# Ordering of the three-part bf16 split of q and k on GpSimd and ScalarE, with its DRAM restacking path

A Trainium2 kernel in raw Bass, reviewed for correctness before it was run.

## The reference

~~~python
import numpy as np
import jax
import jax.numpy as jnp
def _softmax(x, axis=-1):
    return jax.nn.softmax(x, axis=axis)
def _gelu(x):
    return jax.nn.gelu(x, approximate=True)
def _silu(x):
    return jax.nn.silu(x)
def _sigmoid(x):
    return jax.nn.sigmoid(x)
def _layernorm(x, axis=-1, eps=1e-05):
    m = jnp.mean(x, axis=axis, keepdims=True)
    v = jnp.var(x, axis=axis, keepdims=True)
    return (x - m) / jnp.sqrt(v + eps)
def _scatter_add(tgt, idx, src, axis=0):
    return tgt.at[idx].add(src)
def _segment_sum(src, seg, n):
    return jax.ops.segment_sum(src, seg, n)
kernel_name = 'mk_adaln_d1_jaxref_r8_4039b0'
def setup_inputs(seed: int=0):
    np.random.seed(seed)
    _w = jnp.asarray
    def _L0_attn_setup():
        import jax, jax.numpy as jnp
        import numpy as np
        EMBED_DIM = 128
        NUM_HEADS = 16
        HEAD_DIM = EMBED_DIM // NUM_HEADS
        KERNEL_SIZE = 64
        B, L = (2, 256)
        key = jax.random.key(seed)
        ks = jax.random.split(key, 6)
        x = jax.random.normal(ks[0], (B, L, EMBED_DIM), dtype=jnp.float32)
        qkv_w = jax.random.normal(ks[1], (EMBED_DIM, 3 * EMBED_DIM), dtype=jnp.float32) / np.sqrt(EMBED_DIM)
        qkv_b = jnp.zeros((3 * EMBED_DIM,), dtype=jnp.float32)
        out_w = jax.random.normal(ks[2], (EMBED_DIM, EMBED_DIM), dtype=jnp.float32) / np.sqrt(EMBED_DIM)
        out_b = jnp.zeros((EMBED_DIM,), dtype=jnp.float32)
        proj = jax.random.normal(ks[3], (NUM_HEADS, HEAD_DIM, KERNEL_SIZE), dtype=jnp.float32) / np.sqrt(HEAD_DIM)
        return {'x': x, 'qkv_w': qkv_w, 'qkv_b': qkv_b, 'out_w': out_w, 'out_b': out_b, 'proj': proj}
    _L0_attn_in = _L0_attn_setup()
    def _L0_ffn_setup():
        import jax, jax.numpy as jnp
        import numpy as np
        D_MODEL = 128
        D_FF = 512
        NUM_EXPERTS = 8
        key = jax.random.key(seed)
        ks = jax.random.split(key, 8)
        scale_in = 1.0 / np.sqrt(D_MODEL)
        scale_ff = 1.0 / np.sqrt(D_FF)
        x = jax.random.normal(ks[0], (4, 256, D_MODEL), dtype=jnp.float32)
        gate_w = jax.random.uniform(ks[1], (NUM_EXPERTS, D_MODEL), jnp.float32, -scale_in, scale_in)
        gate_b = jax.random.uniform(ks[2], (NUM_EXPERTS,), jnp.float32, -scale_in, scale_in)
        expert_bias = jnp.zeros((NUM_EXPERTS,), dtype=jnp.float32)
        w1 = jax.random.uniform(ks[3], (NUM_EXPERTS, D_MODEL, D_FF), jnp.float32, -scale_in, scale_in)
        b1 = jax.random.uniform(ks[4], (NUM_EXPERTS, D_FF), jnp.float32, -scale_in, scale_in)
        w2 = jax.random.uniform(ks[5], (NUM_EXPERTS, D_FF, D_MODEL), jnp.float32, -scale_ff, scale_ff)
        b2 = jax.random.uniform(ks[6], (NUM_EXPERTS, D_MODEL), jnp.float32, -scale_ff, scale_ff)
        return {'x': x, 'gate_w': gate_w, 'gate_b': gate_b, 'expert_bias': expert_bias, 'w1': w1, 'b1': b1, 'w2': w2, 'b2': b2}
    _L0_ffn_in = _L0_ffn_setup()
    _L0_c = _w((lambda *s: np.random.randn(*s).astype(np.float32) * 0.05)(8, 128))
    _L0_wmod = _w((lambda *s: np.random.randn(*s).astype(np.float32) * 0.05)(128, 6 * 128) * 128 ** (-0.5))
    _d = {'L0_attn_x': _L0_attn_in['x'], 'L0_attn_qkv_w': _L0_attn_in['qkv_w'], 'L0_attn_qkv_b': _L0_attn_in['qkv_b'], 'L0_attn_out_w': _L0_attn_in['out_w'], 'L0_attn_out_b': _L0_attn_in['out_b'], 'L0_attn_proj': _L0_attn_in['proj'], 'L0_ffn_gate_w': _L0_ffn_in['gate_w'], 'L0_ffn_gate_b': _L0_ffn_in['gate_b'], 'L0_ffn_expert_bias': _L0_ffn_in['expert_bias'], 'L0_ffn_w1': _L0_ffn_in['w1'], 'L0_ffn_b1': _L0_ffn_in['b1'], 'L0_ffn_w2': _L0_ffn_in['w2'], 'L0_ffn_b2': _L0_ffn_in['b2'], 'L0_c': _L0_c, 'L0_wmod': _L0_wmod}
    _x0 = _d['L0_attn_x']
    _d['L0_attn_x'] = jax.random.normal(jax.random.fold_in(jax.random.key(seed), 1), (8, 1024, 128), dtype=_x0.dtype)
    del _x0
    return _d
def reference(L0_attn_x, L0_attn_qkv_w, L0_attn_qkv_b, L0_attn_out_w, L0_attn_out_b, L0_attn_proj, L0_ffn_gate_w, L0_ffn_gate_b, L0_ffn_expert_bias, L0_ffn_w1, L0_ffn_b1, L0_ffn_w2, L0_ffn_b2, L0_c, L0_wmod):
    def _L0_attn_ref(x, qkv_w, qkv_b, out_w, out_b, proj):
        import jax, jax.numpy as jnp
        import numpy as np
        EMBED_DIM = 128
        NUM_HEADS = 16
        HEAD_DIM = EMBED_DIM // NUM_HEADS
        KERNEL_SIZE = 64
        B, L = (2, 256)
        Bn, Ln, E = x.shape
        H, D, M = proj.shape
        qkv = x @ qkv_w + qkv_b
        q, k, v = jnp.split(qkv, 3, axis=-1)
        q = q.reshape(Bn, Ln, H, D).transpose(0, 2, 1, 3)
        k = k.reshape(Bn, Ln, H, D).transpose(0, 2, 1, 3)
        v = v.reshape(Bn, Ln, H, D).transpose(0, 2, 1, 3)
        q_prime = jax.nn.relu(jnp.einsum('bhld,hdm->bhlm', q, proj))
        k_prime = jax.nn.relu(jnp.einsum('bhld,hdm->bhlm', k, proj))
        kv_prod = jnp.einsum('bhlm,bhld->bhlmd', k_prime, v)
        kv_cumsum = jnp.cumsum(kv_prod, axis=2)
        context = jnp.einsum('bhlm,bhlmd->bhld', q_prime, kv_cumsum)
        k_cumsum = jnp.cumsum(k_prime, axis=2)
        norm = jnp.einsum('bhlm,bhlm->bhl', q_prime, k_cumsum)
        out = context / (norm[..., None] + 1e-06)
        out = out.transpose(0, 2, 1, 3).reshape(Bn, Ln, E)
        return out @ out_w + out_b
    def _L0_ffn_ref(x, gate_w, gate_b, expert_bias, w1, b1, w2, b2):
        import jax, jax.numpy as jnp
        import numpy as np
        D_MODEL = 128
        D_FF = 512
        NUM_EXPERTS = 8
        gate_logits = jnp.einsum('bsd,ed->bse', x, gate_w) + gate_b + expert_bias
        top_idx = jnp.argmax(gate_logits, axis=-1)
        out = jnp.zeros_like(x)
        for e in range(NUM_EXPERTS):
            mask = (top_idx == e)[..., None].astype(x.dtype)
            h = jax.nn.relu(jnp.einsum('bsd,df->bsf', x, w1[e]) + b1[e])
            y = jnp.einsum('bsf,fd->bsd', h, w2[e]) + b2[e]
            out = out + mask * y
        return out
    x = L0_attn_x
    mod = (_silu(L0_c) @ L0_wmod).reshape(L0_c.shape[0], 6, 1, -1)
    sa, ca, ga, sb, cb, gb = (mod[:, 0], mod[:, 1], mod[:, 2], mod[:, 3], mod[:, 4], mod[:, 5])
    ga = (2 * (ga >= 0) - 1) * jnp.maximum(jnp.abs(ga), 0.25)
    gb = (2 * (gb >= 0) - 1) * jnp.maximum(jnp.abs(gb), 0.25)
    h = _layernorm(x, axis=-1) * (1 + ca) + sa
    x = x + ga * _L0_attn_ref(h, L0_attn_qkv_w, L0_attn_qkv_b, L0_attn_out_w, L0_attn_out_b, L0_attn_proj)
    h = _layernorm(x, axis=-1) * (1 + cb) + sb
    x = x + gb * _L0_ffn_ref(h, L0_ffn_gate_w, L0_ffn_gate_b, L0_ffn_expert_bias, L0_ffn_w1, L0_ffn_b1, L0_ffn_w2, L0_ffn_b2)
    return x
_drawn_inputs = setup_inputs
def setup_inputs(seed=0):
    import zlib
    import numpy as np
    out = dict(_drawn_inputs(seed))
    spreads = {'L0_attn_qkv_b': (0.0, 0.1),
     'L0_attn_out_b': (0.0, 0.304),
     'L0_ffn_expert_bias': (0.0, 0.1)}
    factors = {'L0_attn_proj': 5.68, 'L0_ffn_gate_b': 2.97, 'L0_ffn_b1': 8.0, 'L0_ffn_b2': 8.0}
    for name, (base, spread) in spreads.items():
        noise = np.random.default_rng([zlib.crc32(name.encode()), seed]).standard_normal(out[name].shape)
        drawn = base * np.exp(spread * noise) if base else spread * noise
        out[name] = jnp.asarray(drawn.astype(out[name].dtype))
    for name, factor in factors.items():
        out[name] = (out[name] * factor).astype(out[name].dtype)
    return out
~~~

## The kernel before

This version failed with a data race:

~~~text
RaceCondition: Single-core race (core 0)
WRITE(split_r) without proper synchronization with prior op READ(split_r) which is Pool instruction #30, but this WRITE is only synchronized with Pool instructions through #29.
Prior Instruction I-758 :  PL TensorTensor wait:S[split_act]>=2 out=[dt.bfloat16@parts0_set+512:[[768, 128], [1, 256]]] in=[dt.float32@split_r_set:[[256, 128], [1, 256]], dt.bfloat16@parts0_set+256:[[768, 128], [1, 256]]] op=AluOpType.subtract  update:S[split_pool]++1
Current Instruction I-763 :  PL TensorTensor wait:S[split_act]>=3 out=[dt.float32@split_r_set:[[256, 128], [1, 256]]] in=[dt.float32@qkT_set+256:[[512, 128], [1, 256]], dt.bfloat16@parts1_set:[[768, 128], [1, 256]]] op=AluOpType.subtract  update:S[split_pool]++1
~~~

Parts that the change does not touch are left out, as marked.

~~~python
from contextlib import ExitStack
import concourse.bass as bass
from concourse import mybir
P = 128
BATCH, SEQ, E = 8, 1024, 128
HEADS, HD, FEAT = 16, 8, 64
EXPERTS, DFF = 8, 512
TOKENS = BATCH * SEQ
TILES = TOKENS // P
UNROLL = 4
GROUPS = TILES // UNROLL
PER_BATCH = SEQ // P
PAIRS = HEADS // 2
HW = HD + 1
VW = 224
FW = 96
PARTS = 3
ROWS2 = 2 * HD
SLOT_A, SLOT_W = (0, 1, 2, 0, 1, 0), (0, 0, 0, 1, 1, 2)
STACK = len(SLOT_A) * ROWS2
SW = 96
REGION = TOKENS + P
RW = 400
COL_X, COL_G, COL_ID = E, 2 * E, 3 * E
FTILES = TILES + EXPERTS
FUNROLL = 8
NOWHERE = 16384.0
EPS_LN, EPS_NORM = 1e-5, 1e-6
BIG = 3.0e38
# ... lines 30 to 33 left out
ALU = mybir.AluOpType
ACT = mybir.ActivationFunctionType
AX = mybir.AxisListType
# ... lines 37 to 40 left out
def adaln_block(nc, x, qkv_w, qkv_b, out_w, out_b, proj, gate_w, gate_b, expert_bias, w1, b1, w2, b2, c, wmod, out):
    ctx = ExitStack()
    with ctx:
        def sb(name, shape, dt=F32):
            return ctx.enter_context(nc.sbuf_tensor(name, shape, dt))
        def pb(name, shape):
            return ctx.enter_context(nc.psum_tensor(name, shape, F32))
        def sem(name):
            return ctx.enter_context(nc.semaphore(name))
        parts_dram = nc.dram_tensor("parts_dram", [2, PAIRS, PARTS, ROWS2, 2 * P], BF16).ap()
        dispatch = nc.dram_tensor("dispatch", [EXPERTS * REGION, RW], F32).ap()
# ... lines 52 to 106 left out
        wmod_sb = kf[1][:, 0:6 * E]
        mod_raw = kf[0][0:BATCH, 0:6 * E].rearrange("p (k e) -> p k e", k=6)
        mod_tmp = scoresT[0:BATCH, 0:6, :].rearrange("p (a b) e -> p a b e", a=3)
        proj_f, proj_sum = q_blk[0][0:STACK, :, 0, :], q_blk[1][0:STACK, :, 0, :]
        state = [sb(f"state{k}", [P, SW]) for k in range(2)]
        o_sb = [sb(f"o_sb{k}", [P, 4 * P]) for k in range(2)]
        den, o_n, onT = sb("den", [P, 2, HEADS]), sb("o_n", [P, HEADS, HD]), sb("onT", [P, P])
        xg = sb("xg", [P, 4, E])
        stats2, mv2, std2, xn2 = sb("stats2", [P, 6]), sb("mv2", [P, 2]), sb("std2", [P, 2]), sb("xn2", [P, E])
        h_tmp = sb("h_tmp", [P, E])
        stage = [sb(f"stage{k}", [P, RW]) for k in range(4)]
        h2T = sb("h2T", [P, P])
        logits, top, score, best = sb("logits", [P, EXPERTS]), sb("top", [P, 1]), sb("score", [P, EXPERTS]), sb("best", [P, 1])
        onehot = sb("onehot", [P, EXPERTS], BF16)
        pos, pos_m, slot = sb("pos", [P, EXPERTS]), sb("pos_m", [P, EXPERTS]), sb("slot", [P, 1])
        slot_i = [sb(f"slot_i{k}", [P, 1], U32) for k in range(4)]
        filled = sb("filled", [P, EXPERTS])
        n_f, n_i, n_s = sb("n_f", [P, EXPERTS]), sb("n_i", [P, EXPERTS], I32), sb("n_s", [P, EXPERTS], I32)
        n_t, t_begin, t_end, t_off = (sb(n, [P, EXPERTS]) for n in ("n_t", "t_begin", "t_end", "t_off"))
        ee = sb("ee", [P, EXPERTS, EXPERTS])
        sel_a, sel_b, sel = (q_blk[0][:, :, :, :].rearrange("p j h t -> p (j h t)")[:, k * 640:k * 640 + FTILES * EXPERTS]
                             .rearrange("p (j e) -> p j e", e=EXPERTS) for k in range(3))
        valid, rows_f, exps_f, nowhere = (sb(n, [P, FTILES]) for n in ("valid", "rows_f", "exps_f", "nowhere"))
        rows_a, rows_b = sb("rows_a", [P, FTILES]), sb("rows_b", [P, FTILES])
        rows_i, exps_i = sb("rows_i", [P, FTILES], I32), sb("exps_i", [P, FTILES], I32)
        pad_at = sb("pad_at", [P, EXPERTS], U32)
        xt = [sb(f"xt{k}", [P, RW]) for k in range(4)]
        spare = q_blk[1][:, :, :, :].rearrange("p j h t -> p (j h t)")
        xt += [spare[:, k * RW:(k + 1) * RW] for k in range(FUNROLL - 4)]
        xtT = sb("xtT", [P, 2, P])
        hid, hidT = (scoresT[:, 8 * w:8 * w + 8, :].rearrange("p (k c) t -> p k (c t)", k=2) for w in range(2))
        y1, y2 = sb("y1", [P, 2, E]), sb("y2", [P, 2, E])
        res = [kfT[:, k, :] for k in range(FUNROLL)]
        res_i = [sb(f"res_i{k}", [P, 1], U32) for k in range(FUNROLL)]
        ring = pb("ring", [P, 4, 512])
        o_ps = pb("o_ps", [P, 512])
        f_ps = pb("f_ps", [P, 2, 512])
        m_ps = pb("m_ps", [P, 512])
        s = {n: sem(n) for n in (
            "waited", "weights_in", "proj_in", "split_act", "split_pool", "parts_out", "stack0", "stack1", "ffn_weights_in", "pool_consts", "dve_setup", "pe_setup", "act_setup", "pool_setup",
            "x_in0", "x_in1", "x_in2", "x_in3", "ln1_steps", "std1_done", "xT_ready", "hT_done", "qkv_ready",
            "qk_done", "v_done", "s_ready", "s_masked", "q_ready", "q_lo_done", "q_hi_done", "k_ready", "k_done",
            "kf_ready", "kf_done", "o_ready", "o_copied", "f_ready", "state_steps", "oT_ready", "norm_steps",
            "onT_ready", "onT_done", "proj_ready", "ln2_steps", "std2_done", "xg_done", "h_steps", "payload_done",
            "h2T_ready", "h2T_done", "gate_ready", "gate_steps", "rank_ready", "rank_steps",
            "scat0", "scat1", "scat2", "scat3", "pads_out", "table_steps",
            *(f"xt{k}" for k in range(FUNROLL)), "xtT_ready", "xtT_done", "hid_ready", "hid_done", "hidT_ready",
            "hidT_done", "y_ready", "y_steps", "res_done", "res_i_done", *(f"out{k}" for k in range(FUNROLL)))}
        stacked = [s[f"stack{k}"] for k in range(2)]
        x_loaded = [s[f"x_in{k}"] for k in range(4)]
        scattered = [s[f"scat{k}"] for k in range(4)]
        xt_loaded = [s[f"xt{k}"] for k in range(FUNROLL)]
        stored = [s[f"out{k}"] for k in range(FUNROLL)]
        N_W, N_PROJ = 11, 2 * len(SLOT_A)
        N_FFN_LOADS = 3 + EXPERTS
        SETUP_ZERO = 2
        SETUP_SILU, SETUP_CT, SETUP_ROWS = 43, 45, 57
        SETUP_DONE = SETUP_ROWS + 2 + 3 * BATCH + 4
        PADS_KNOWN, TABLES_DONE = 1, 22
        x_t = x.rearrange("b (n p) e -> (b n) p e", p=P).rearrange("t p e -> (t p) e")
        out_rows = out.rearrange("b s e -> (b s) e")
        def steps(engine, body, first, last):
            lo, hi = 1, GROUPS - 1
            for n in range(first, lo * UNROLL):
                body(n, n // UNROLL, n % UNROLL, lambda k, n=n: 0 <= n + k < TILES)
            with engine.Fori(lo, hi) as i:
                for u in range(UNROLL):
                    body(i * UNROLL + u, i, u, lambda k: True)
            for n in range(hi * UNROLL, last + 1):
                body(n, n // UNROLL, n % UNROLL, lambda k, n=n: 0 <= n + k < TILES)
        def ffn_steps(engine, body):
            last = FTILES // FUNROLL - 1
            for m in range(-2, FUNROLL):
                body(m, m // FUNROLL, m % FUNROLL, lambda k, m=m: 0 <= m + k < FTILES)
            with engine.Fori(1, last) as i:
                for u in range(FUNROLL):
                    body(i * FUNROLL + u, i, u, lambda k: True)
            for m in range(last * FUNROLL, FTILES + 1):
                body(m, m // FUNROLL, m % FUNROLL, lambda k, m=m: 0 <= m + k < FTILES)
        def y_ps(k):
            return o_ps[:, 0:E] if k == 0 else f_ps[:, 0, 0:E]
        def turn2(n, gr, u):
            return n // 2 + 1 if isinstance(n, int) else 2 * gr + u // 2 + 1
        def settled(eng):
            eng.sem_inc(s["waited"], 1)
        FIRST, LAST = -3, TILES + 2
        block = ctx.enter_context(nc.Block())
        @block.sync
        def _(sp):
            def load(dst, src, signal):
                sp.dma_start(dst, src).then_inc(s[signal], 16)
            load(c_sb[:, :], c, "weights_in")
            load(wmod_sb[:, :], wmod, "weights_in")
            load(wqkv_sb[:, :], qkv_w, "weights_in")
            load(wo_sb[:, :], out_w, "weights_in")
            load(gw_nat[:, :], gate_w, "weights_in")
            load(vb_row[:, :], qkv_b[2 * E:3 * E][None, :].to_broadcast([P, E]), "weights_in")
            load(ob_row[:, :], out_b[None, :].to_broadcast([P, E]), "weights_in")
            load(gb_row[:, :], gate_b[None, :].to_broadcast([P, EXPERTS]), "weights_in")
            load(eb_row[:, :], expert_bias[None, :].to_broadcast([P, EXPERTS]), "weights_in")
            with nc.allow_non_contiguous_dma(reason="bias columns"):
                load(qb_col[:, :], qkv_b[0:E][:, None], "weights_in")
                load(kb_col[:, :], qkv_b[E:2 * E][:, None], "weights_in")
            for t in range(4):
                sp.dma_start(x_in[t][:, :], x_t[t * P:(t + 1) * P, :]).then_inc(x_loaded[t], 16)
            sp.wait_ge(s["dve_setup"], SETUP_ZERO)
            for k in range(len(SLOT_A)):
                for h in range(2):
                    load(proj_f[k * ROWS2 + h * HD:k * ROWS2 + (h + 1) * HD, :, h * FEAT:(h + 1) * FEAT],
                         proj.rearrange("(j h) d m -> h d j m", h=2)[h], "proj_in")
            load(w1_sb[:, :, :], w1.rearrange("e d f -> d e f"), "ffn_weights_in")
            for e in range(EXPERTS):
                load(w2_sb[:, e, :].rearrange("p (c d) -> p c d", c=DFF // P),
                     w2[e, :, :].rearrange("(c p) d -> p c d", p=P), "ffn_weights_in")
            load(b1_row[:, :, :], b1.rearrange("e f -> (e f)")[None, :].to_broadcast([P, EXPERTS * DFF])
                 .rearrange("p (e f) -> p e f", e=EXPERTS), "ffn_weights_in")
            load(b2_row[:, :, :], b2.rearrange("e f -> (e f)")[None, :].to_broadcast([P, EXPERTS * E])
                 .rearrange("p (e f) -> p e f", e=EXPERTS), "ffn_weights_in")
            def step(n, gr, u, exists):
                t_now = n + 4
                if exists(4) and not (isinstance(n, int) and t_now < 4):
                    sp.wait_ge(s["ln1_steps"], 4 * n + 4)
                    settled(sp)
                    sp.wait_ge(s["xg_done"], n + 1)
                    settled(sp)
                    sp.dma_start(x_in[u][:, :], x_t[bass.ds(t_now * P, P), :]).then_inc(x_loaded[u], 16)
                if exists(2):
                    t, par = n + 2, u % 2
                    wait(sp, stacked[par], turn2(n, gr, u) * 48)
                    sp.wait_ge(s["split_pool"], 2 * t + 2)
                    for k in range(PARTS):
                        sp.dma_start(parts_dram[par, :, k, :, :],
                                     parts[par][:, k, :, :].rearrange("p q t -> p (q t)")).then_inc(s["parts_out"], 16)
                    settled(sp)
                    sp.wait_ge(s["parts_out"], 48 * t + 48)
                    settled(sp)
                    wait(sp, s["kf_ready"], 2 * n + 2)
                    for rows, first in ((3, 0), (2, 3), (1, 5)):
                        sp.dma_start(stack[par][first * ROWS2:(first + rows) * ROWS2, :, :, :].rearrange("p j q t -> p j (q t)"),
                                     parts_dram[par, :, 0:rows, :, :].rearrange("j k r c -> (k r) j c")).then_inc(stacked[par], 16)
            steps(sp, step, FIRST, LAST)
            sp.wait_ge(s["table_steps"], TABLES_DONE)
            for k in range(4):
                sp.wait_ge(scattered[k], 16 * GROUPS)
            sp.wait_ge(s["pads_out"], 16 * EXPERTS)
            def load_rows(j, u):
                settled(sp)
                at = sp.value_load(rows_i[0:1, bass.ds(j, 1)], min_val=0, max_val=EXPERTS * REGION - P)
                sp.dma_start(xt[u][:, :], dispatch[bass.ds(at, P), :]).then_inc(xt_loaded[u], 16)
            for u in range(FUNROLL):
                load_rows(u, u)
            with sp.Fori(1, FTILES // FUNROLL) as i:
                for u in range(FUNROLL):
                    sp.wait_ge(s["res_done"], (i - 1) * FUNROLL + u + 1)
                    settled(sp)
                    load_rows(i * FUNROLL + u, u)
        @block.gpsimd
        def _(pool):
            g = nc.gpsimd
            g.memset(slot_of_part[:, :], 1.0).then_inc(s["pool_consts"], 1)
            g.memset(ident[:, :], 0.0).then_inc(s["pool_consts"], 1)
            g.memset(causal[:, :], 1.0).then_inc(s["pool_consts"], 1)
            g.memset(earlier[:, :], 1.0).then_inc(s["pool_consts"], 1)
            g.memset(batch_sel[:, :, :], 0.0).then_inc(s["pool_consts"], 1)
            g.memset(before[:, :, :], 1.0).then_inc(s["pool_consts"], 1)
            g.memset(ones[:, :], 1.0).then_inc(s["pool_consts"], 1)
            pool.wait_ge(s["pool_consts"], 7)
            for k, (first, end) in enumerate(((0, 48), (48, 80), (80, 96))):
                g.affine_select(out=slot_of_part[:, k:k + 1], in_=slot_of_part[:, k:k + 1], compare_op=ALU.is_ge, fill=0.0,
                                base=-first, pattern=[[0, 1]], channel_multiplier=1).then_inc(s["pool_consts"], 1)
                pool.wait_ge(s["pool_consts"], 8 + 2 * k)
                g.affine_select(out=slot_of_part[:, k:k + 1], in_=slot_of_part[:, k:k + 1], compare_op=ALU.is_gt, fill=0.0,
                                base=end, pattern=[[0, 1]], channel_multiplier=-1).then_inc(s["pool_consts"], 1)
            g.affine_select(out=ident[:, :], in_=ident[:, :], compare_op=ALU.not_equal, fill=1.0, base=0,
                            pattern=[[-1, P]], channel_multiplier=1).then_inc(s["pool_consts"], 1)
            g.affine_select(out=causal[:, :], in_=causal[:, :], compare_op=ALU.is_ge, fill=0.0, base=0,
                            pattern=[[1, P]], channel_multiplier=-1).then_inc(s["pool_consts"], 1)
            g.affine_select(out=earlier[:, :], in_=earlier[:, :], compare_op=ALU.is_gt, fill=0.0, base=0,
                            pattern=[[1, P]], channel_multiplier=-1).then_inc(s["pool_consts"], 1)
            g.affine_select(out=batch_sel[:, :, :], in_=batch_sel[:, :, :], compare_op=ALU.not_equal, fill=1.0,
                            base=0, pattern=[[-1, BATCH], [0, P]], channel_multiplier=1).then_inc(s["pool_consts"], 1)
            g.affine_select(out=before[:, :, :], in_=before[:, :, :], compare_op=ALU.is_gt, fill=0.0, base=0,
                            pattern=[[1, EXPERTS], [-1, EXPERTS]], channel_multiplier=0).then_inc(s["pool_consts"], 1)
            g.iota(iota_i[:, 0:FTILES], pattern=[[1, FTILES]], base=0, channel_multiplier=0).then_inc(s["pool_consts"], 1)
            g.iota(iota_i[:, 80:88], pattern=[[-1, EXPERTS]], base=EXPERTS, channel_multiplier=0).then_inc(s["pool_consts"], 1)
            g.iota(iota_i[:, 88:96], pattern=[[REGION, EXPERTS]], base=0, channel_multiplier=0).then_inc(s["pool_consts"], 1)
            g.iota(iota_i[:, 96:97], pattern=[[1, 1]], base=0, channel_multiplier=1).then_inc(s["pool_consts"], 1)
            g.iota(iota_i[:, 128:128 + TILES], pattern=[[P, TILES]], base=0, channel_multiplier=1).then_inc(s["pool_consts"], 1)
            pool.wait_ge(s["dve_setup"], SETUP_DONE)
            def step(n, gr, u, exists):
                def grp(k):
                    return gr + (u + k) // 4
                if exists(1):
                    t, k = n + 1, (u + 1) % 4
                    pool.wait_ge(x_loaded[k], 16 * (grp(1) + 1))
                    wait(pool, s["ln2_steps"], 5 * (n - 3) + 1)
                    settled(pool)
                    g.tensor_tensor(xg[:, k, :], x_in[k][:, :], ob_g[:, grp(1), :], ALU.add).then_inc(s["xg_done"], 1)
                if exists(2):
                    t, par = n + 2, u % 2
                    pool.wait_ge(s["split_act"], 2 * t + 1)
                    g.tensor_tensor(split_r[:, :, :], qkT[:, par, :, :], parts[par][:, 0, :, :],
                                    ALU.subtract).then_inc(s["split_pool"], 1)
                    pool.wait_ge(s["split_act"], 2 * t + 2)
                    g.tensor_tensor(parts[par][:, 2, :, :], split_r[:, :, :], parts[par][:, 1, :, :],
                                    ALU.subtract).then_inc(s["split_pool"], 1)
                if exists(-1):
                    t, k = n - 1, (u - 1) % 4
                    wait(pool, scattered[k], 16 * grp(-1))
                    settled(pool)
                    g.tensor_copy(stage[k][:, COL_G:COL_G + E], mod_bc[:, grp(-1), 2, :]).then_inc(s["payload_done"], 1)
                    g.tensor_copy(stage[k][:, COL_ID:COL_ID + 1], token_no[:, bass.ds(t, 1)]).then_inc(s["payload_done"], 1)
                    wait(pool, s["h_steps"], 2 * t)
                    pool.wait_ge(s["ln2_steps"], 5 * t + 5)
                    settled(pool)
                    g.tensor_tensor(h_tmp[:, :], xn2[:, :], mod_bc[:, grp(-1), 1, :], ALU.mult).then_inc(s["h_steps"], 1)
                    pool.wait_ge(s["h_steps"], 2 * t + 1)
                    settled(pool)
                    g.tensor_tensor(stage[k][:, 0:E], h_tmp[:, :], mod_bc[:, grp(-1), 0, :],
                                    ALU.add).then_inc(s["h_steps"], 1)
                if exists(-3):
                    t, k = n - 3, (u - 3) % 4
                    pool.wait_ge(s["rank_steps"], 4 * t + 4)
                    pool.wait_ge(s["h_steps"], 2 * t + 2)
                    pool.wait_ge(s["payload_done"], 2 * t + 2)
                    pool.wait_ge(s["ln2_steps"], 5 * t + 1)
                    settled(pool)
                    g.indirect_dma_start(out=dispatch[:, :], out_offset=bass.IndirectOffsetOnAxis(ap=slot_i[k][:, 0:1], axis=0),
                                         in_=stage[k][:, :], in_offset=None).then_inc(scattered[k], 16)
            steps(pool, step, FIRST, LAST)
            pool.wait_ge(s["table_steps"], PADS_KNOWN)
            for e in range(EXPERTS):
                g.indirect_dma_start(out=dispatch[:, :], out_offset=bass.IndirectOffsetOnAxis(ap=pad_at[:, e:e + 1], axis=0),
                                     in_=pad_rows[:, :], in_offset=None).then_inc(s["pads_out"], 16)
            def finish(j, u, i):
                wait(pool, stored[u], 16 * i)
                pool.wait_ge(s["y_steps"], 3 * j + 3)
                g.tensor_tensor(res[u][:, :], y2[:, u % 2, :], xt[u][:, COL_X:COL_X + E], ALU.add).then_inc(s["res_done"], 1)
                pool.wait_ge(s["res_done"], j + 1)
                settled(pool)
                g.indirect_dma_start(out=out_rows, out_offset=bass.IndirectOffsetOnAxis(ap=res_i[u][:, 0:1], axis=0),
                                     in_=res[u][:, :], in_offset=None, bounds_check=TOKENS - 1,
                                     oob_is_err=False).then_inc(stored[u], 16)
            for u in range(FUNROLL):
                finish(u, u, 0)
            with pool.Fori(1, FTILES // FUNROLL) as i:
                for u in range(FUNROLL):
                    finish(i * FUNROLL + u, u, i)
            for u in range(FUNROLL):
                pool.wait_ge(stored[u], 16 * (FTILES // FUNROLL))
        @block.scalar
        def _(act):
            a = nc.scalar
            act.wait_ge(s["weights_in"], 16 * N_W)
            a.activation(c_tmp[:, 0, :], c_sb[:, :], ACT.Exp, scale=-1.0).then_inc(s["act_setup"], 1)
            def step(n, gr, u, exists):
                def grp(k):
                    return gr + (u + k) // 4
                if exists(2):
                    t = n + 2
                    act.wait_ge(s["xT_ready"], t + 1)
                    wait(act, s["qkv_ready"], t)
                    b2_ = grp(2)
                    settled(act)
                    a.activation(hT[:, :], m_ps[:, 0:P], ACT.Identity, scale=caT_g(b2_),
                                 bias=saT_g(b2_)).then_inc(s["hT_done"], 1)
                    act.wait_ge(s["qkv_ready"], t + 1)
                    wait(act, s["split_pool"], 2 * n + 1)
                    a.activation(qkT[:, u % 2, 0, :], m_ps[:, 0:P], ACT.Identity, bias=qb_col[:, 0:1]).then_inc(s["qk_done"], 1)
                    a.activation(qkT[:, u % 2, 1, :], m_ps[:, P:2 * P], ACT.Identity, bias=kb_col[:, 0:1]).then_inc(s["qk_done"], 1)
                if exists(3):
                    act.wait_ge(s["ln1_steps"], 4 * (n + 3) + 2)
                    a.activation(std1[:, 0:1], mv1[:, 1:2], ACT.Sqrt, bias=eps_ln[:, 0:1]).then_inc(s["std1_done"], 1)
                if exists(2):
                    t, par = n + 2, u % 2
                    wait(act, s["parts_out"], 48 * n + 48)
                    act.wait_ge(s["qk_done"], 2 * t + 2)
                    a.activation(parts[par][:, 0, :, :], qkT[:, par, :, :], ACT.Copy).then_inc(s["split_act"], 1)
                    act.wait_ge(s["split_pool"], 2 * t + 1)
                    a.activation(parts[par][:, 1, :, :], split_r[:, :, :], ACT.Copy).then_inc(s["split_act"], 1)
                base = 2 * (u + 1)
                if exists(1):
                    t, par = n + 1, (u + 1) % 2
                    wait(act, s["o_ready"], n + 1 - 1)
                    for h in range(2):
                        act.wait_ge(s["q_ready"], 2 * t + h + 1)
                        a.activation(q_blk[par][0:64, 4 * h:4 * h + 4, 0, :],
                                     ring[0:64, (base + 4 + h) % 4, :].rearrange("p (j t) -> p j t", j=4),
                                     ACT.Relu).then_inc(s["q_lo_done"], 1)
                if exists(-1):
                    act.wait_ge(s["onT_ready"], n)
                    wait(act, s["proj_ready"], n - 1)
                    a.activation(onT[:, :], m_ps[:, 0:P], ACT.Copy).then_inc(s["onT_done"], 1)
                if exists(1):
                    t = n + 1
                    wait(act, s["s_ready"], 4 * n + 4)
                    for h in range(2):
                        act.wait_ge(s["k_ready"], 2 * t + h + 1)
                        a.activation(kfT[:, 4 * h:4 * h + 4, :],
                                     ring[:, (base + 6 + h) % 4, :].rearrange("p (j t) -> p j t", j=4),
                                     ACT.Relu).then_inc(s["k_done"], 1)
                if exists(-1):
                    act.wait_ge(s["ln2_steps"], 5 * (n - 1) + 3)
                    a.activation(std2[:, 0:1], mv2[:, 1:2], ACT.Sqrt, bias=eps_ln[:, 0:1]).then_inc(s["std2_done"], 1)
                if exists(-2):
                    act.wait_ge(s["h2T_ready"], n - 1)
                    wait(act, s["gate_ready"], n - 2)
                    a.activation(h2T[:, :], m_ps[:, 0:P], ACT.Copy).then_inc(s["h2T_done"], 1)
                if exists(1):
                    t, par = n + 1, (u + 1) % 2
                    wait(act, s["f_ready"], n + 1 - 1)
                    for h in range(2):
                        act.wait_ge(s["kf_ready"], 2 * t + h + 1)
                        a.activation(kf[par][:, 512 * h:512 * h + 512], ring[:, (base + 8 + h) % 4, :],
                                     ACT.Relu).then_inc(s["kf_done"], 1)
            def caT_g(i):
                return caT[:, :, :].rearrange("p b k -> p (b k)")[:, bass.ds(i, 1)]
            def saT_g(i):
                return saT[:, :, :].rearrange("p b k -> p (b k)")[:, bass.ds(i, 1)]
            act.wait_ge(s["dve_setup"], SETUP_DONE)
            steps(act, step, FIRST, LAST)
            def ffn(m, gr, u, exists):
                if exists(2):
                    act.wait_ge(s["xtT_ready"], m + 3)
                    wait(act, s["hid_ready"], m + 1)
                    a.activation(xtT[:, u % 2, :], m_ps[:, 0:P], ACT.Copy).then_inc(s["xtT_done"], 1)
                if exists(0):
                    act.wait_ge(s["hidT_ready"], m + 1)
                    wait(act, s["y_ready"], m - 1)
                    a.activation(hidT[:, u % 2, :], ring[:, 2 + u % 2, :], ACT.Relu).then_inc(s["hidT_done"], 1)
            ffn_steps(act, ffn)
        @block.vector
        def _(dve):
            v = nc.vector
            count = [0]
            def setup(ins, chained=True):
                count[0] += 1
                ins.then_inc(s["dve_setup"], 1)
                if chained:
                    dve.wait_ge(s["dve_setup"], count[0])
            for k in range(2):
                setup(v.memset(q_blk[k][:, :, :, :], 0.0), False)
            for k in range(2):
                setup(v.memset(state[k][:, :], 0.0), False)
            for k in range(4):
                setup(v.memset(vaug[k][:, 0:HEADS * HW], 1.0), False)
                setup(v.memset(vaug[k][:, HEADS * HW:VW], 0.0), False)
                setup(v.memset(stage[k][:, COL_ID:RW], 0.0), False)
            setup(v.memset(eps_ln[:, :], EPS_LN), False)
            setup(v.memset(pad_rows[:, :], 0.0), False)
            setup(v.memset(lim_hi[:, :], BIG), False)
            setup(v.memset(lim_lo[:, :], -BIG))
            setup(v.memset(pad_rows[:, COL_ID:COL_ID + 1], float(TOKENS)), False)
            setup(v.memset(lim_hi[:, 0:GROUPS:2], 0.0), False)
            setup(v.memset(lim_lo[:, 0:GROUPS:2], 0.0))
            dve.wait_ge(s["pool_consts"], 23)
            setup(v.tensor_copy(tile_no[:, :], iota_i[:, 0:FTILES]), False)
            setup(v.tensor_copy(expert_no[:, :], iota_i[:, 0:EXPERTS]), False)
            setup(v.tensor_copy(expert_rank[:, :], iota_i[:, 80:88]), False)
            setup(v.tensor_copy(region_at[:, :], iota_i[:, 88:96]), False)
            setup(v.tensor_copy(filled[:, :], iota_i[:, 88:96]), False)
            setup(v.tensor_copy(row_no[:, :], iota_i[:, 96:97]), False)
            setup(v.tensor_copy(token_no[:, :], iota_i[:, 128:128 + TILES]), False)
            dve.wait_ge(s["proj_in"], 16 * N_PROJ)
            setup(v.tensor_copy(proj_st[:, :, :], proj_f))
            setup(v.tensor_tensor(proj_f, proj_f, proj_st[:, :, :], ALU.subtract), False)
            setup(v.tensor_scalar(proj_sum, proj_st[:, :, :], slot_of_part[:, 0:1], None, ALU.mult))
            for k in (1, 2):
                setup(v.tensor_copy(proj_st[:, :, :], proj_f))
                if k == 1:
                    setup(v.tensor_tensor(proj_f, proj_f, proj_st[:, :, :], ALU.subtract), False)
                setup(v.scalar_tensor_tensor(out=proj_sum, in0=proj_st[:, :, :], scalar=slot_of_part[:, k:k + 1],
                                             in1=proj_sum, op0=ALU.mult, op1=ALU.add))
            setup(v.tensor_copy(proj_st[:, :, :], proj_sum))
            dve.wait_ge(s["act_setup"], 1)
            setup(v.tensor_tensor(gbias[:, :], gb_row[:, :], eb_row[:, :], ALU.add), False)
            setup(v.tensor_scalar(c_tmp[:, 1, :], c_tmp[:, 0, :], 1.0, None, ALU.add))
            setup(v.reciprocal(c_tmp[:, 2, :], c_tmp[:, 1, :]))
            setup(v.tensor_tensor(c_sb[:, :], c_sb[:, :], c_tmp[:, 2, :], ALU.mult))
            assert count[0] == SETUP_SILU, count[0]
            dve.wait_ge(s["pe_setup"], 2)
            setup(v.tensor_copy(cT[:, :], m_ps[:, 0:BATCH]), False)
            setup(v.tensor_copy(gwT[:, :], m_ps[:, 8:8 + EXPERTS]))
            assert count[0] == SETUP_CT, count[0]
            dve.wait_ge(s["pe_setup"], 4)
            setup(v.tensor_copy(mod_raw[:, 0:3, :], ring[0:BATCH, 0, 0:384].rearrange("p (k e) -> p k e", k=3)), False)
            setup(v.tensor_copy(mod_raw[:, 3:6, :], ring[0:BATCH, 1, 0:384].rearrange("p (k e) -> p k e", k=3)))
            gates = mod_raw[:, 2:6:3, :]
            setup(v.tensor_scalar(mod_tmp[:, 0, :, :], gates, -1.0, None, ALU.mult))
            setup(v.tensor_tensor(mod_tmp[:, 1, :, :], mod_tmp[:, 0, :, :], gates, ALU.max))
            setup(v.tensor_scalar(mod_tmp[:, 0, :, :], mod_tmp[:, 1, :, :], 0.25, None, ALU.max))
            setup(v.tensor_scalar(mod_tmp[:, 1, :, :], gates, 0.0, 2.0, ALU.is_ge, ALU.mult))
            setup(v.tensor_scalar(mod_tmp[:, 2, :, :], mod_tmp[:, 1, :, :], -1.0, None, ALU.add))
            setup(v.tensor_tensor(mod_rows[:, 0:4:3, :], mod_tmp[:, 0, :, :], mod_tmp[:, 2, :, :], ALU.mult), False)
            setup(v.tensor_copy(mod_rows[:, 1, :], mod_raw[:, 3, :]), False)
            setup(v.tensor_scalar(mod_rows[:, 2, :], mod_raw[:, 4, :], 1.0, None, ALU.add), False)
            setup(v.tensor_copy(mod_rows[:, 4, :], mod_raw[:, 0, :]), False)
            setup(v.tensor_scalar(mod_rows[:, 5, :], mod_raw[:, 1, :], 1.0, None, ALU.add))
            assert count[0] == SETUP_ROWS, count[0]
            dve.wait_ge(s["pe_setup"], 5)
            setup(v.tensor_copy(saT[:, :, :], m_ps[:, 16:24][:, :, None].to_broadcast([P, BATCH, 2])), False)
# ... lines 508 to 706 left out
        def _(pe):
# ... lines 708 to 725 left out
            USES = [("xT", 2, [("hT_done", 1, 1)]),
# ... lines 727 to 888 left out
_INS = ["L0_attn_x", "L0_attn_qkv_w", "L0_attn_qkv_b", "L0_attn_out_w", "L0_attn_out_b", "L0_attn_proj",
        "L0_ffn_gate_w", "L0_ffn_gate_b", "L0_ffn_expert_bias", "L0_ffn_w1", "L0_ffn_b1", "L0_ffn_w2", "L0_ffn_b2",
        "L0_c", "L0_wmod"]
_OUT = ((BATCH, SEQ, E), "float32")
def kernel(**inputs):
# ... lines 894 to 898 left out
    for name in _INS:
        a = _np.ascontiguousarray(inputs[name])
        arrays[f"in_{name}"] = a
        args.append(nc.dram_tensor(f"in_{name}", a.shape, mybir.dt.from_np(a.dtype), kind="ExternalInput").ap())
    shape, dtype = _OUT
    args.append(nc.dram_tensor("out_x", shape, mybir.dt.from_np(_np.dtype(dtype)), kind="ExternalOutput").ap())
# ... lines 905 to 908 left out
~~~

## The change

The kernel splits each fp32 q/k tile into three bf16 parts. ScalarE rounds, GpSimd subtracts into the shared residual `split_r`, and the parts are restacked through `parts_dram` so that one bf16 matmul recovers near-fp32 precision. The change makes GpSimd wait for its own earlier split instructions, through `split_pool`, before it overwrites `split_r` for the next tile. The rest of the pipeline stays as it was.

~~~diff
--- before.py
+++ after.py
@@ -303,8 +303,9 @@
                     settled(pool)
                     g.tensor_tensor(xg[:, k, :], x_in[k][:, :], ob_g[:, grp(1), :], ALU.add).then_inc(s["xg_done"], 1)
                 if exists(2):
                     t, par = n + 2, u % 2
+                    wait(pool, s["split_pool"], 2 * t)
                     pool.wait_ge(s["split_act"], 2 * t + 1)
                     g.tensor_tensor(split_r[:, :, :], qkT[:, par, :, :], parts[par][:, 0, :, :],
                                     ALU.subtract).then_inc(s["split_pool"], 1)
                     pool.wait_ge(s["split_act"], 2 * t + 2)
~~~

## The check

The check is the build for the chip, then a run in the instruction-level simulator with its race detector on. The run must end, and the outputs must be finite and agree with the reference within bounds. The ways it can end:

A. it passes
B. a data race: two accesses to the same memory (SBUF, PSUM or DRAM) that nothing orders, a PSUM bank conflict among them
C. a semaphore race: a wait that different increments can meet, or an increment or clear that is not ordered with a wait and can change what the wait sees
D. deadlock or hang: instructions wait on each other for ever, whether the build finds the cycle, the simulator stops, or the run times out
E. NaN or inf turns up in an output or on the way
F. wrong values: finite, but they differ from the reference by more than the check allows
G. a read of memory that was never written or still holds another tile's data, or an access out of bounds
H. the build refuses the kernel: no space, an operand or instruction that the hardware rules do not allow, or a check of the builder such as low-precision accumulation
I. the chip stops the program with an error

## The review, before the run

**The reported pair, `split_r`.** Tile t has this chain:
- Pool subtract 1 writes `split_r`, raising `split_pool` to 2t+1.
- ACT copies it to part 1, raising `split_act` to 2t+2.
- Pool subtract 2 reads it, raising `split_pool` to 2t+2.

The old wait `split_act >= 2t+1` covered ACT's read for tile t-1. It reached Pool only through subtract 1 of t-1, which matches "synchronized through #29". The Trainium skill's GPSIMD page says consecutive Pool instructions are not a barrier between the eight cores, so the report was fair.

The new `wait(pool, s["split_pool"], 2 * t)` needs every increment of tiles 0 to t-1. For t=1 it asks for 2, which is exactly the flagged read. At t=0 the value is 0, and the helper is evidently the form that skips non-positive values, since it is also called with negative ones. In the Fori, `t = n + 2` is an expression, as in the neighbouring waits.

**Can the new wait block?** All 2t increments come from instructions earlier in the same Pool stream, and none depends on a later Pool instruction. `wait(pool, s["h_steps"], 2 * t)` already has this form. Only Pool raises `split_pool`, and its split instructions are now fully serial, so no wait can be met by the wrong increment.

**`qkT[par]`.** ACT rewrites it for tile n+2 after `split_pool >= 2n+1`, which is subtract 1 of tile n. That subtract waited for ACT's own part-0 copy, so ACT's earlier read is covered too. The copy for the current tile waits `qk_done >= 2t+2`. Safe.

**`parts[par]`.** ACT waits `parts_out >= 48 * n + 48`, meaning all three stores of tile t-2 are complete, before it writes part 0. Pool's part-2 write inherits this through `split_act`. Its own older write to part 2 is covered by the new wait. SP stores after `split_pool >= 2t+2`, which carries ACT's two copies with it. Safe.

**`parts_dram[par]` and `stack[par]`.** Before overwriting DRAM, SP waits `turn2(n, gr, u) * 48`. This gives 0 for n=-2 and n=-1, 48 for n=0 and n=1, and 96 for n=2, matching three 16-count loads per tile of that parity. It waits for all of `parts_out` before reading back, so tiles never mix on that semaphore. `stack[par]` is refilled after `kf_ready >= 2n+2`. That is right if the kf matmuls are PE's last use of the stack, as the ring slot order (+4, +6, +8) suggests. The PE code is not shown.

**Layout.** Row e = 16j + 8h + d lands in `[j, k, r]` with r = 8h + d. The stack loads (3,0), (2,3), (1,5) reproduce `SLOT_A`. The masks 0–48, 48–80 and 80–96 reproduce `SLOT_W`. The dropped products are near fp32 rounding.

**Setup.** The visible counts reach 43, 45 and 57 as asserted. `proj_f` leaves values in rows 64–95 of `q_blk[0]`, and `proj_sum` does the same in `q_blk[1]`. They must be zeroed again in the hidden setup; the four extra counts in `SETUP_DONE` leave room for that.

**Deadlock across engines.** ACT at step n waits for Pool's subtract 1 of step n. Before that, Pool must finish step n-1, which needs `ln2_steps` of tile n-2 and `rank_steps` of tile n-4. The former needs ACT's `std2` at step n-1. PE's q matmul for n+1 needs SP step n-1. No visible edge leads back to the stalled ACT step.

**Other Pool reuse.** `xg`, `stage`, `h_tmp` and `res` each have a consumer or self wait before rewriting. Dynamic-operand instructions have `settled`. The new wait guards a static operand, so it needs none.

**Least trust.** PE's consumption of `stack[par]` and the hidden re-zeroing of `q_blk` deserve the least trust. The earlier run stopped at tile 1, so later split reuse and steady state are not shown to have run. The build itself already accepted these shapes.

Chances: A 64%, B 13%, C 3%, D 7%, E 1%, F 8%, G 2%, H 1%, I 1%.

Forecast: A.

## The result

The version passed the check.

## Why

The two versions differ by one line. The first failed on `split_r`; the second passed, so that wait decides the result.

**The reported pair.** I-758 waits `S[split_act]>=2` and writes `parts0_set`. That is the second subtract of tile 0, where 2t+2 = 2. I-763 waits `S[split_act]>=3` and writes `split_r_set`. That is the first subtract of tile 1, where 2t+1 = 3.

Before the change, the strongest thing I-763 knew about Pool came through ScalarE. ScalarE's part-1 copy of tile 0 waits `split_pool` at 1, which is only the first subtract. The second subtract, the last reader of `split_r`, raises `split_pool` to 2, and nothing on the path to I-763 had waited for that.

The new line `wait(pool, s["split_pool"], 2 * t)` asks for 2 at t = 1. In general it asks for both subtracts of every earlier tile. The other reader of `split_r`, ScalarE's part-1 copy, was already covered by `pool.wait_ge(s["split_act"], 2 * t + 1)`.

**The count.** A value one lower, 2t-1, would cover only the first subtract of tile t-1 and leave the reported race. A value one higher, 2t+1, would make Pool wait at t = 0 for an increment that the very next instruction gives, and so hang. Neither was run. With 2t, every increment needed comes from earlier in the same Pool stream, so the line cannot close a cycle.

**`parts[par]`.** ScalarE waits `wait(act, s["parts_out"], 48 * n + 48)` before rewriting part 0. That is three stores of 16 for each tile through tile t-2. Pool's write of part 2 follows through `split_act`. SP stored the older tile only after `sp.wait_ge(s["split_pool"], 2 * t + 2)`, so Pool's own older write was ordered even without the new line.

**`qkT[par]`.** `wait(act, s["split_pool"], 2 * n + 1)` holds ScalarE until the first subtract of tile n has read the buffer. That subtract itself followed ScalarE's part-0 read. ScalarE's part-1 copy of tile n, earlier in its own stream, had already waited for the same count through `act.wait_ge(s["split_pool"], 2 * t + 1)`, so this line repeats an order that the stream already has.

**`parts_dram[par]`.** SP overwrites it after `wait(sp, stacked[par], turn2(n, gr, u) * 48)`. That gives 0 at n = -2 and -1, 48 at n = 0 and 1, and 96 at n = 2. Each tile makes three loads of 16 on its parity's semaphore. SP reads the new data back only after the full `48 * t + 48` of `parts_out`.

**Values.** The pass shows that the three-part product, the slot layout and the expert routing stay within the bounds for these inputs.

The evidence does not settle which left-out line, if any, clears rows 64–95 of `q_blk` after the projection setup, nor how PE orders its reads of `stack[par]`. It shows only that the whole kernel agreed and raised no report. No run isolates the other waits, so which of them are strictly needed is not run.

## On a chip

The Trainium skill's pages on ScalarE's activation tables allow Exp an error budget of 400 ULP and Sqrt 65536. A run on a chip could therefore differ slightly from the reference and flip a near tie in the expert choice. Nothing shown tells whether these inputs contain such a tie.

## The review in hindsight

The forecast was right. The deciding step was setting the new value against the report: "For t=1 it asks for 2, which is exactly the flagged read." The next step closed the opposite risk by noting that all 2t increments come from earlier in the same Pool stream.

One argument was looser than it looked. The review called the report "fair" on the ground that consecutive Pool instructions are no barrier between the eight cores. The Trainium skill's GPSIMD page puts that hazard on partitions that a different core wrote. Here both subtracts cover `split_r` with the same 128 partitions, element by element, so each core revisits only its own sixteen. That page therefore does not show that the old order would have gone wrong on silicon. The race detector required an explicit wait all the same, and the check includes the detector.

A smaller point: the review credits the new wait with covering Pool's older write of part 2. The chain through SP's `split_pool` wait and ScalarE's `parts_out` wait already ordered it.

## What to carry to other kernels

When one scratch buffer is reused each tile, list every reader and check that the next writer is ordered after each of them, including a reader on the writer's own engine. About the writer's own earlier instructions, a handshake through another engine proves no more than that engine had waited for; here it reached the first of two instructions. When adding a wait on an engine's own semaphore, check that every increment it needs comes earlier in that engine's stream, with the first trip's value worked out.
